# A change to a kernel

A Trainium2 kernel in raw Bass. Each change is traced through the code before it is run; then its result is given, and at the end why.

## The inputs

From the reference program:

~~~python
kernel_name = 'mk_lm_tower_d4_tok_ids512_r4_46eee4'
~~~

The reference program's inputs, by name, type and shape:

~~~text
x: int32 [2, 1024]
L0_tok_feature_table: float32 [121, 37]
L0_tok_special_embed: float32 [4, 128]
L0_tok_W1: float32 [37, 64]
L0_tok_b1: float32 [64]
L0_tok_W2: float32 [64, 128]
L0_tok_b2: float32 [128]
L0_attn_Wq: float32 [128, 128]
L0_attn_bq: float32 [128]
L0_attn_Wk: float32 [128, 128]
L0_attn_bk: float32 [128]
L0_attn_Wv: float32 [128, 128]
L0_attn_bv: float32 [128]
L0_ffn_fc1_w: float32 [512, 128]
L0_ffn_fc1_b: float32 [512]
L0_ffn_fc2_w: float32 [64, 512]
L0_ffn_fc2_b: float32 [64]
L1_attn_w_attn: float32 [128, 1544]
L1_attn_w_proj: float32 [512, 128]
L1_ffn_ln_g: float32 [128]
L1_ffn_ln_b: float32 [128]
L1_ffn_w_r: float32 [8, 128]
L1_ffn_b_r: float32 [8]
L1_ffn_W1: float32 [8, 128, 512]
L1_ffn_b1: float32 [8, 512]
L1_ffn_W2: float32 [8, 512, 128]
L1_ffn_b2: float32 [8, 128]
L2_attn_w_qkv: float32 [384, 128]
L2_attn_w_proj: float32 [128, 128]
L2_attn_b_proj: float32 [128]
L2_ffn_pos_w: float32 [128, 1, 3]
L2_ffn_pos_b: float32 [128]
L2_ffn_qkv_w: float32 [384, 128]
L2_ffn_qkv_b: float32 [384]
L2_ffn_wo_w: float32 [128, 128]
L2_ffn_wo_b: float32 [128]
L3_attn_Lambda_re: float32 [64]
L3_attn_Lambda_im: float32 [64]
L3_attn_B: float32 [64, 128, 2]
L3_attn_C: float32 [128, 64, 2]
L3_attn_D: float32 [128]
L3_attn_log_step: float32 [64]
L3_ffn_gate_w: float32 [128, 16]
L3_ffn_gate_b: float32 [16]
L3_ffn_shared_w1: float32 [128, 192]
L3_ffn_shared_b1: float32 [192]
L3_ffn_shared_w2: float32 [96, 128]
L3_ffn_shared_b2: float32 [128]
L3_ffn_shared_act: float32 [5]
L3_ffn_expert_w1: float32 [16, 128, 192]
L3_ffn_expert_b1: float32 [16, 192]
L3_ffn_expert_w2: float32 [16, 96, 128]
L3_ffn_expert_b2: float32 [16, 128]
L3_ffn_expert_act: float32 [16, 5]
~~~

## The kernel

This version passes the check below. Parts that the changes do not touch are left out, as marked.

~~~python
from contextlib import ExitStack
import numpy as np
import concourse.bass as bass
from concourse import mybir
F32 = mybir.dt.float32
I32 = mybir.dt.int32
ACT = mybir.ActivationFunctionType
ALU = mybir.AluOpType
AX = mybir.AxisListType
P = 128
D = 128
B = 2
# ... lines 13 to 15 left out
CH = S // P
VOC = 121
# ... lines 18 to 21 left out
    def sem(name):
        m.signals.append(nc.alloc_semaphore(prefix + name))
        return m.signals[-1]
# ... lines 25 to 35 left out
RET_H, RET_D = 8, 64
CONST_COLS = {"ident": 128, "interp": 128, "pairmean": 128, "one": 128, "sel8": 8 * 128, "ropecos": S, "ropesin": S,
              "expand": 256, "pid": 1, "lower8": 64, "lower16": 256}
def constants():
    out = {}
    out["ident"] = np.eye(P, dtype=np.float32)
# ... lines 42 to 67 left out
def layernorm(nc, m, name, src, dst, dstT, gain=None, shift=None):
    with ExitStack() as ctx:
# ... lines 70 to 72 left out
        sem = signals(nc, m, f"{name}_")
# ... lines 74 to 104 left out
        def _(pe):
            for t in range(TILES):
                pe.wait_ge(normed, t + 1)
                ins = pe.transpose(ps[:, t // 4, (t % 4) * P:(t % 4 + 1) * P], dst[:, t, :], m.ident)
# ... lines 109 to 111 left out
        def _(act):
            for g in range(TILES // 4):
                act.wait_ge(turned, g + 1)
                out = dstT[:, g * BANK:(g + 1) * BANK]
                if gain is None:
                    act.activation(out, ps[:, g, :], ACT.Copy)
                else:
                    act.activation(out, ps[:, g, :], ACT.Identity, bias=shift, scale=gain)
def load_stage(nc, m, w):
    with ExitStack() as ctx:
        def raw(name, shape, dt=F32):
            return ctx.enter_context(nc.sbuf_tensor(f"raw_{name}", shape, dt))
        sem = signals(nc, m, "")
# ... lines 125 to 172 left out
        def _(act):
            for dst, src in act_loads:
                act.dma_start(dst, src, allow_slow_non_contiguous=True).then_inc(w_turn, 16)
            for i, (_, dst) in enumerate(jobs):
                act.wait_ge(turned, i + 1)
                r, c = dst.shape
                act.activation(dst, ps[0:r, i % 8, 0:c], ACT.Copy).then_inc(copied, 1)
        @block.tensor
        def _(pe):
            pe.wait_ge(w_first, 16 * len(sp_loads))
            for i, (src, dst) in enumerate(jobs):
# ... lines 184 to 188 left out
                pe.transpose(ps[0:r, i % 8, 0:c], src, m.ident[0:c, 0:c]).then_inc(turned, 1)
def stage_l0_tables(nc, m, w):
    with ExitStack() as ctx:
        def sb(name, shape, dt=F32):
            return ctx.enter_context(nc.sbuf_tensor(f"l0_{name}", shape, dt))
        sem = signals(nc, m, "l0_")
# ... lines 195 to 202 left out
        rden = sb("rden", [VOC, B])
# ... lines 204 to 217 left out
        def _(pe):
            pe.transpose(ps_a[0:37, 0:VOC], m.feat[:, :], m.ident[0:VOC, 0:VOC]).then_inc(pe_step, 1)
# ... lines 220 to 226 left out
            pe.transpose(ps_e[:, 0:VOC], emb_n[:, :], m.ident[0:VOC, 0:VOC]).then_inc(pe_step, 1)
# ... lines 228 to 238 left out
            for b in range(B):
                pe.wait_ge(act_step, 8 + b)
                pe.transpose(ps_f[0:VOC, b * VOC:(b + 1) * VOC], prob[:, b, :], m.ident[0:VOC, 0:VOC]).then_inc(pe_step, 1)
# ... lines 242 to 246 left out
        def _(act):
            act.wait_ge(pe_step, 1)
            act.activation(featT[:, :], ps_a[0:37, 0:VOC], ACT.Copy).then_inc(act_step, 1)
            act.wait_ge(pe_step, 2)
            act.activation(m.w1f[:, :], ps_f[:, :], ACT.Copy).then_inc(act_step, 1)
# ... lines 252 to 256 left out
            act.activation(emb_nT[:, :], ps_e[:, 0:VOC], ACT.Copy).then_inc(act_step, 1)
# ... lines 258 to 266 left out
            act.activation(probT[:, :, :].rearrange("p b v -> p (b v)"), ps_f[0:VOC, 0:B * VOC], ACT.Copy).then_inc(act_step, 1)
# ... lines 268 to 288 left out
        def _(dve):
# ... lines 290 to 312 left out
            for b in range(B):
                ins = dve.tensor_scalar(diag[:, b, :], m.ident[0:VOC, 0:VOC], absent[:, b:b + 1], None, ALU.mult)
# ... lines 315 to 324 left out
            for b in range(B):
                att = ps_a[0:VOC, b * 256:b * 256 + D + 1]
                dve.wait_ge(pe_step, 14)
                link(dve.reciprocal(rden[:, b:b + 1], att[:, D:D + 1]))
                link(dve.scalar_tensor_tensor(h1[:, b, :], att[:, 0:D], rden[:, b:b + 1], emb[:, :], ALU.mult, ALU.add))
# ... lines 330 to 334 left out
def stage_l0_ffn(nc, m, w):
    NP = N // 2
    with ExitStack() as ctx:
        def sb(name, shape, dt=F32):
            return ctx.enter_context(nc.sbuf_tensor(f"l0f_{name}", shape, dt))
        sem = signals(nc, m, "l0f_")
# ... lines 341 to 347 left out
        ps_o = ctx.enter_context(nc.psum_tensor("l0f_ps_o", [P, 2, BANK], F32))
# ... lines 349 to 353 left out
        def _(pe):
# ... lines 355 to 375 left out
            for t in range(TILES):
# ... lines 377 to 380 left out
                out = ps_o[:, g % 2, (t % 4) * P:(t % 4 + 1) * P]
# ... lines 382 to 386 left out
        def _(act):
            for b in range(B):
                act.wait_ge(pairs_summed, b + 1)
                act.activation(sT[:, b * BANK:(b + 1) * BANK], ps_s[:, b, :], ACT.Copy).then_inc(pairs_copied, 1)
# ... lines 391 to 396 left out
        def _(dve):
# ... lines 398 to 405 left out
            for g in range(TILES // 4):
                dve.wait_ge(out_ready, g + 1)
                dve.tensor_copy(m.h[:, 4 * g:4 * g + 4, :], ps_o[:, g % 2, :].rearrange("p (t d) -> p t d", t=4)).then_inc(out_done, 1)
# ... lines 409 to 414 left out
        def sb(name, shape, dt=F32):
            return ctx.enter_context(nc.sbuf_tensor(f"l1_{name}", shape, dt))
# ... lines 417 to 426 left out
def l1_gates(nc, m, r):
    with ExitStack() as ctx:
        def sb(name, shape, dt=F32):
            return ctx.enter_context(nc.sbuf_tensor(f"l1g_{name}", shape, dt))
        sem = signals(nc, m, "l1g_")
# ... lines 432 to 441 left out
        def _(pe):
# ... lines 443 to 453 left out
            for t in range(TILES):
                ins = pe.transpose(ps_l[:, 0, t * RET_H:(t + 1) * RET_H], r.LT[:, t * P:(t + 1) * P], m.ident[0:RET_H, 0:RET_H])
# ... lines 456 to 468 left out
        def _(act):
# ... lines 470 to 473 left out
            for t in range(TILES):
                act.wait_ge(v_ready, t + 1)
                act.activation(r.v[:, t, :, 0:RET_D], ps_v[:, t % 2, :].rearrange("p (h d) -> p h d", h=RET_H), ACT.Copy)\
# ... lines 477 to 483 left out
        def _(dve):
# ... lines 485 to 496 left out
            link(dve.reciprocal(w1[:, :], w1[:, :]))
# ... lines 498 to 519 left out
def l1_heads(nc, m, r):
# ... lines 521 to 524 left out
    with ExitStack() as ctx:
        def sb(name, shape, dt=F32):
            return ctx.enter_context(nc.sbuf_tensor(f"l1h_{name}", shape, dt))
        sem = signals(nc, m, "l1h_")
# ... lines 529 to 535 left out
        rden = sb("rden", [P, CH, RET_H])
# ... lines 537 to 558 left out
        def _(pe):
            pe.wait_ge(m.s_wproj1, 16)
            with pe.Fori(0, B) as b:
                def rope(hp):
                    for n in range(4):
                        job, kind, half = 4 * hp + n, n // 2, n % 2
                        cols = slice(kind * HD + hp * P, kind * HD + (hp + 1) * P)
                        x = m.xnT[:, bass.ds(b * S + half * BANK, BANK)]
# ... lines 567 to 570 left out
                def scores(h):
# ... lines 572 to 574 left out
                    pe.nop(nofuse=True)
                    for half in range(2):
                        ins = pe.matmul(wide[:, slot, half * BANK:(half + 1) * BANK], m.sel8[0:8, h * P:(h + 1) * P],
                                        r.LT[:, bass.ds(b * S + half * BANK, BANK)], start=True, stop=True)
# ... lines 579 to 599 left out
                def values(h):
                    pe.wait_ge(diag_ready, b * RET_H + h + 1)
                    pe.wait_ge(off_squared, b * 7 * RET_H + 7 * (h + 1))
                    for g in range(4):
                        y = yps[:, (4 * h + g) % 2, :]
                        pe.wait_ge(y_used, b * YJOBS + max(4 * h + g - 1, 0))
                        for e in range(2):
                            i = 2 * g + e
                            for j in range(i):
                                block_at = OFF[j] + (i - j - 1) * P
                                pe.matmul(y[:, e * 130:e * 130 + 65], sq[:, h % 2, block_at:block_at + P],
                                          r.v[:, bass.ds(b * CH + j, 1), h, :].rearrange("p a d -> p (a d)"), start=(j == 0), stop=(j == i - 1))
                            ins = pe.matmul(y[:, e * 130 + 65:e * 130 + 130], sqd[:, h % 2, i * P:(i + 1) * P],
                                            r.v[:, bass.ds(b * CH + i, 1), h, :].rearrange("p a d -> p (a d)"), start=True, stop=True)
# ... lines 614 to 616 left out
                for g in range(CH // 2):
# ... lines 618 to 621 left out
                    for e in range(2):
                        for c in range(4):
                            ins = pe.transpose(wide[:, slot, e * BANK + c * P:e * BANK + (c + 1) * P],
                                               yn[:, 2 * g + e, c * P:(c + 1) * P], m.ident)
# ... lines 626 to 635 left out
        def _(dve):
            with dve.Fori(0, B) as b:
# ... lines 638 to 646 left out
                def scores(h):
# ... lines 648 to 650 left out
                    dve.tensor_tensor(decay[:, h % 2, :].rearrange("p (i t) -> p i t", i=CH),
                                      wide[:, job % 2, :].rearrange("p (i t) -> p i t", i=CH),
                                      r.Lcol[:, bass.ds(b * CH, CH), h].unsqueeze(2).broadcast_to([P, CH, P]),
                                      ALU.subtract).then_inc(gap_ready, 1)
                    dve.wait_ge(gap_ready, b * RET_H + h + 1)
                    dve.sem_inc(wide_free[job % 2], 1)
                    dve.wait_ge(y_filled, b * YJOBS + 4 * max(h - 1, 0))
                    for j in range(CH - 1):
# ... lines 659 to 661 left out
                        dve.tensor_tensor(sq[:, h % 2, OFF[j]:OFF[j] + width].rearrange("p (i t) -> p i t", t=P),
                                          wide[:, job % 2, 0:width].rearrange("p (i t) -> p i t", t=P),
                                          r.keyfade[:, bass.ds(b, 1), j, j + 1:CH, h].rearrange("p a i -> p (a i)").unsqueeze(2)
                                          .broadcast_to([P, CH - 1 - j, P]), ALU.mult).then_inc(scaled, 1)
                        dve.wait_ge(scaled, b * 7 * RET_H + 7 * h + j + 1)
                        dve.sem_inc(wide_free[job % 2], 1)
# ... lines 668 to 670 left out
                def values(h):
                    for g in range(4):
                        y = yps[:, (4 * h + g) % 2, 0:260].rearrange("p (e k d) -> p e k d", e=2, k=2)
                        dve.wait_ge(y_filled, b * YJOBS + 4 * h + g + 1)
                        fade = r.fade[:, bass.ds(b * CH + 2 * g, 2), h]
# ... lines 676 to 690 left out
                dve.tensor_scalar(rden[:, :, :], yraw[:, :, :, RET_D], 1e-6, None, ALU.max).then_inc(norm_step, 1)
                dve.wait_ge(norm_step, b * 3 + 1)
                dve.reciprocal(rden[:, :, :], rden[:, :, :]).then_inc(norm_step, 1)
                dve.wait_ge(norm_step, b * 3 + 2)
                for i in range(CH):
                    ins = dve.tensor_tensor(yn[:, i, :].rearrange("p (h d) -> p h d", h=RET_H), yraw[:, i, :, 0:RET_D],
                                            rden[:, i, :].unsqueeze(2).broadcast_to([P, RET_H, RET_D]), ALU.mult)
                ins.then_inc(norm_step, 1)
                for g in range(CH // 2):
                    yjob = 4 * RET_H + g
                    dve.wait_ge(y_filled, b * YJOBS + yjob + 1)
                    hh = m.h[:, bass.ds(b * CH + 2 * g, 2), :]
                    dve.tensor_tensor(hh, hh, yps[:, yjob % 2, 0:2 * P].rearrange("p (e d) -> p e d", e=2), ALU.add).then_inc(y_used, 1)
        @block.scalar
        def _(act):
            with act.Fori(0, B) as b:
                def scores(h):
# ... lines 708 to 714 left out
                    act.sem_inc(wide_free[job % 2], 1)
# ... lines 716 to 722 left out
                for g in range(CH // 2):
# ... lines 724 to 726 left out
                    act.activation(yT[:, g % 2, :, :].rearrange("p e n -> p (e n)"), wide[:, job % 2, :], ACT.Copy).then_inc(yT_ready, 1)
                    act.wait_ge(yT_ready, b * 4 + g + 1)
                    act.sem_inc(wide_free[job % 2], 1)
        @block.gpsimd
        def _(pool):
            with pool.Fori(0, B) as b:
# ... lines 733 to 740 left out
                def scores(h):
                    pool.wait_ge(exp_ready, b * RET_H + h + 1)
                    pool.nop(nofuse=True)
# ... lines 744 to 749 left out
def router(nc, m, r, name, E, wrT, lower, extra):
    G = E + extra
    with ExitStack() as ctx:
        def sb(x, shape, dt=F32):
            return ctx.enter_context(nc.sbuf_tensor(f"{name}_{x}", shape, dt))
        sem = signals(nc, m, f"{name}_")
# ... lines 756 to 770 left out
        def _(pe):
# ... lines 772 to 778 left out
            for t in range(TILES):
                ins = pe.transpose(ps_g[0:G, t // 4, (t % 4) * P:(t % 4 + 1) * P], r.gates[:, t, :], m.ident)
# ... lines 781 to 792 left out
        def _(act):
            act.wait_ge(dve_step, 4)
            act.activation(r.gates[:, :, 0:E], lg[:, :, :], ACT.Exp).then_inc(exps, 1)
            for g in range(4):
                act.wait_ge(turned, g + 1)
                act.activation(gT[:, g * BANK:(g + 1) * BANK], ps_g[0:G, g, :], ACT.Copy).then_inc(copied, 1)
        @block.vector
        def _(dve):
# ... lines 801 to 823 left out
            link(dve.reciprocal(mx[:, :], mx[:, :]))
# ... lines 825 to 833 left out
def l1_experts(nc, m, r):
    E, UNITS = 8, 8
    with ExitStack() as ctx:
        def sb(name, shape, dt=F32):
            return ctx.enter_context(nc.sbuf_tensor(f"l1e_{name}", shape, dt))
        sem = signals(nc, m, "l1e_")
# ... lines 840 to 848 left out
        def _(sp):
            with sp.Fori(0, E // 2) as it:
                for k in range(2):
                    e = it * 2 + k
                    sp.wait_ge(down_ready, it * UNITS)
                    sp.dma_start(w1[:, k, :], r.W1_dram[bass.ds(e, 1), :, :].rearrange("e p f -> p (e f)")).then_inc(slot_in[k], 16)
                    sp.dma_start(w2[:, k, :, :], r.W2_dram[bass.ds(e, 1), :, :].rearrange("e (c p) d -> p (e c) d", p=P)).then_inc(slot_in[k], 16)
                    sp.dma_start(b1[:, k, :], r.b1_dram[bass.ds(e, 1), :].rearrange("e (c p) -> p (e c)", p=P),
# ... lines 857 to 892 left out
        def _(dve):
            with dve.Fori(0, E // 2) as it:
                for u in range(UNITS):
                    k, g = u // 4, u % 4
                    dve.wait_ge(down_ready, it * UNITS + u + 1)
                    for t in range(4):
                        hh = m.h[:, 4 * g + t, :]
                        ins = dve.scalar_tensor_tensor(hh, ps_d[:, u % 2, t * P:(t + 1) * P],
                                                       r.gates[:, 4 * g + t, bass.ds(it * 2 + k, 1)], hh, ALU.mult, ALU.add)
# ... lines 902 to 905 left out
        def sb(name, shape, dt=F32):
            return ctx.enter_context(nc.sbuf_tensor(f"l1f_{name}", shape, dt))
# ... lines 908 to 931 left out
def stage_l2_attn(nc, m, w):
    H, HW, ROLL, WIN = 8, 16, 32, 64
    with ExitStack() as ctx:
        def sb(name, shape, dt=F32):
            return ctx.enter_context(nc.sbuf_tensor(f"l2_{name}", shape, dt))
        sem = signals(nc, m, "l2_")
# ... lines 938 to 958 left out
        ps_o = ctx.enter_context(nc.psum_tensor("l2_ps_o", [P, BANK], F32))
        qkv_ready, qkv_in, qk_ready = (sem(x) for x in ("qkv_ready", "qkv_in", "qk_ready"))
        dve_step, exps, o_ready, o_turned, oT_in, moved, yT_in, out_ready, out_used = (
            sem(x) for x in ("dve_step", "exps", "o_ready", "o_turned", "oT_in", "moved", "yT_in", "out_ready", "out_used"))
# ... lines 963 to 965 left out
        def _(pe):
            pe.wait_ge(const_in, 32)
            for b in range(B):
                for g in range(2 * b, 2 * b + 2):
# ... lines 970 to 977 left out
                    pe.wait_ge(o_ready, g + 1)
                    if g >= 1:
                        pe.wait_ge(oT_in, g)
                    for t in range(4):
                        ins = pe.transpose(ps_t[:, t * P:(t + 1) * P], o[:, t, :], m.ident)
# ... lines 983 to 991 left out
                for g in range(2 * b, 2 * b + 2):
                    if g >= 1:
                        pe.wait_ge(out_used, g)
                    for t in range(4):
                        n = (4 * g + t) % CH
                        pe.matmul(ps_o[:, t * P:(t + 1) * P], yT[:, n * P:(n + 1) * P], m.wproj2[:, :], start=True, stop=False)
                        ins = pe.matmul(ps_o[:, t * P:(t + 1) * P], m.one[0:1, :], b_proj[:, :], start=False, stop=True)
                    ins.then_inc(out_ready, 1)
        @block.scalar
        def _(act):
            act.activation(prime[:, :], m.pid, ACT.Exp, scale=-1.0)
            with act.Fori(0, B) as b:
                for half in range(2):
                    g = b * 2 + half
                    act.wait_ge(qkv_ready, g + 1)
                    act.wait_ge(o_ready, g)
                    act.activation(qkv[:, :, :], ps_q[:, :, 0:3 * D], ACT.Copy).then_inc(qkv_in, 1)
# ... lines 1009 to 1012 left out
                    if half == 0:
                        act.activation(oT[:, S - ROLL:S], ps_t[:, 0:ROLL], ACT.Copy)
                        act.activation(oT[:, 0:BANK - ROLL], ps_t[:, ROLL:BANK], ACT.Copy).then_inc(oT_in, 1)
                    else:
                        act.activation(oT[:, BANK - ROLL:S - ROLL], ps_t[:, :], ACT.Copy).then_inc(oT_in, 1)
# ... lines 1018 to 1021 left out
                for h in range(H):
                    act.activation(to[:, 0:15, h, :], of[:, h // 2, h % 2, 0:15, :], ACT.Copy)
                for half in range(2):
                    place = (to[:, 15, 0:4, :] if half == 0 else yT[:, 0:ROLL].rearrange("p (h r) -> p h r", r=8))
                    ins = act.activation(place.rearrange("p (q a) r -> p q a r", a=2), of[:, 2 * half:2 * half + 2, :, 15, :], ACT.Copy)
# ... lines 1027 to 1037 left out
        def _(dve):
            with dve.Fori(0, B) as b:
                for half in range(2):
# ... lines 1041 to 1056 left out
                    link(dve.reciprocal(mx1, mx1))
# ... lines 1058 to 1064 left out
                    dve.sem_inc(o_ready, 1)
                for half in range(2):
                    g = b * 2 + half
                    dve.wait_ge(out_ready, g + 1)
                    hh = m.h[:, bass.ds(g * 4, 4), :]
                    dve.tensor_tensor(hh, hh, ps_o[:, :].rearrange("p (t d) -> p t d", t=4), ALU.add).then_inc(out_used, 1)
TOPK = 16
TH, TW = 8, 16
def stage_l2_ffn(nc, m, w):
    layernorm(nc, m, "ln_l2f", m.h, m.xn, m.xnT)
    with ExitStack() as ctx:
        def sb(name, shape, dt=F32):
            return ctx.enter_context(nc.sbuf_tensor(f"t_{name}", shape, dt))
        r = Core()
        r.xc = sb("xc", [P, N])
        r.v = sb("v", [P, TILES, TH, TW + 1])
        r.wpad = sb("wpad", [P, 2, 2, P])
        r.bpad = sb("bpad", [P, 2, 2])
        r.wo_b = sb("wo_b", [1, D])
        topk_prepare(nc, m, r, w)
        topk_attend(nc, m, r)
def topk_prepare(nc, m, r, w):
    with ExitStack() as ctx:
        def sb(name, shape, dt=F32):
            return ctx.enter_context(nc.sbuf_tensor(f"tp_{name}", shape, dt))
        sem = signals(nc, m, "tp_")
        posw, posb, qkvb = sb("posw", [P, 3]), sb("posb", [P, 1]), sb("qkvb", [1, 3 * D])
        brow = sb("brow", [1, 2, 2, P])
        ps_v = ctx.enter_context(nc.psum_tensor("tp_ps_v", [P, 2, BANK], F32))
        ps_b = ctx.enter_context(nc.psum_tensor("tp_ps_b", [P, BANK], F32))
        loaded, dve_step, pool_step, v_ready, v_done, b_ready = (
            sem(x) for x in ("loaded", "dve_step", "pool_step", "v_ready", "v_done", "b_ready"))
        block = ctx.enter_context(nc.Block())
        @block.sync
        def _(sp):
            sp.dma_start(posw[:, :], w["L2_ffn_pos_w"].rearrange("d a k -> d (a k)")).then_inc(loaded, 16)
            sp.dma_start(posb[:, :], col(w["L2_ffn_pos_b"]), allow_slow_non_contiguous=True).then_inc(loaded, 16)
            sp.dma_start(qkvb[:, :], row(w["L2_ffn_qkv_b"])).then_inc(loaded, 16)
            sp.dma_start(r.wo_b[:, :], row(w["L2_ffn_wo_b"])).then_inc(loaded, 16)
            sp.wait_ge(loaded, 64)
        @block.gpsimd
        def _(pool):
            pool.memset(r.v[:, :, :, TW:TW + 1], 1.0)
            pool.memset(r.wpad[:, :, :, :], 0.0).then_inc(pool_step, 1)
            pool.memset(brow[:, :, :, :], 0.0).then_inc(pool_step, 1)
            pool.wait_ge(loaded, 64)
            pool.wait_ge(pool_step, 2)
            for kind in range(2):
                pool.tensor_copy(r.wpad[:, kind, :, :].rearrange("p g (h x) -> p (g h) x", x=32)[:, :, 0:TW],
                                 m.wqkv3[:, kind, :].rearrange("p (gh d) -> p gh d", d=TW)).then_inc(pool_step, 1)
                pool.tensor_copy(brow[:, kind, :, :].rearrange("p g (h x) -> p (g h) x", x=32)[:, :, 0:TW],
                                 qkvb[:, kind * D:(kind + 1) * D].rearrange("p (gh d) -> p gh d", d=TW)).then_inc(pool_step, 1)
        @block.tensor
        def _(pe):
            pe.wait_ge(pool_step, 6)
            for n in range(4):
                ins = pe.matmul(ps_b[:, n:n + 1], brow[0:1, n // 2, n % 2, :], m.one[0:1, 0:1], start=True, stop=True)
            ins.then_inc(b_ready, 1)
            pe.wait_ge(dve_step, 6)
            for t in range(TILES):
                if t >= 2:
                    pe.wait_ge(v_done, t - 1)
                pe.matmul(ps_v[:, t % 2, 0:D], r.xc[:, t * P:(t + 1) * P], m.wqkv3[:, 2, :], start=True, stop=False)
                pe.matmul(ps_v[:, t % 2, 0:D], m.one[0:1, :], qkvb[:, 2 * D:3 * D], start=False, stop=True).then_inc(v_ready, 1)
        @block.scalar
        def _(act):
            for t in range(TILES):
                act.wait_ge(v_ready, t + 1)
                act.activation(r.v[:, t, :, 0:TW], ps_v[:, t % 2, 0:D].rearrange("p (h d) -> p h d", h=TH), ACT.Copy).then_inc(v_done, 1)
        @block.vector
        def _(dve):
            steps = [0]
            def link(ins):
                steps[0] += 1
                ins.then_inc(dve_step, 1)
                dve.wait_ge(dve_step, steps[0])
            dve.wait_ge(loaded, 64)
            mid = posw[:, 1:2]
            link(dve.tensor_scalar(mid, mid, 1.0, None, ALU.add))
            link(dve.tensor_scalar(r.xc[:, :], m.xnT[:, :], mid, posb[:, 0:1], ALU.mult, ALU.add))
            for b in range(B):
                a, z = b * S, (b + 1) * S
                link(dve.scalar_tensor_tensor(r.xc[:, a + 1:z], m.xnT[:, a:z - 1], posw[:, 0:1], r.xc[:, a + 1:z], ALU.mult, ALU.add))
                link(dve.scalar_tensor_tensor(r.xc[:, a:z - 1], m.xnT[:, a + 1:z], posw[:, 2:3], r.xc[:, a:z - 1], ALU.mult, ALU.add))
            dve.wait_ge(b_ready, 1)
            dve.tensor_copy(r.bpad[:, :, :].rearrange("p a b -> p (a b)"), ps_b[:, 0:4])
def topk_attend(nc, m, r):
    SC = float(D) ** -0.5
    PAIR, FIRST, AHEAD = 2 * TH, 5, 3
    KEPT = 4
    nc.disable_value_cache = True
    with ExitStack() as ctx:
        def sb(name, shape, dt=F32):
# ... lines 1158 to 1177 stand in the diff
        PAIRS = CH // 2
        def sequence(eng, b, step):
            def place(tp):
                return eng.snap(b * (PAIRS * PAIR) + tp * PAIR), eng.snap(b * CH + tp * 2), tp * (2 * P)
            item0, tile0, query0 = place(0)
            for i in range(FIRST):
                step(item0, tile0, query0, i, False)
            with eng.Fori(0, PAIRS - 1) as tp:
                item0, tile0, query0 = place(tp)
                for i in range(FIRST, PAIR + FIRST):
                    step(item0, tile0, query0, i, False)
            item0, tile0, query0 = place(PAIRS - 1)
            for i in range(FIRST, PAIR + FIRST):
                step(item0, tile0, query0, i, True)
        @block.tensor
        def _(pe):
            with pe.Fori(0, B) as b:
                def logits(item0, tile0, i):
                    h, odd, n = i % TH, (i // TH) % 2, item0 + i
                    grp, a = h // 4, 32 * (h % 4)
                    if h == 0:
                        pe.wait_ge(q_in, tile0 + (i // TH + 1))
                    pe.wait_ge(s_free, n + 1)
                    for half in range(2):
                        ins = pe.matmul(ps_s[:, i % 2, half * BANK:(half + 1) * BANK], qs[a:a + TW, odd, grp, :],
                                        kT[a:a + TW, grp, half * BANK:(half + 1) * BANK], start=True, stop=True)
                    ins.then_inc(s_ready, 1)
                def step(item0, tile0, query0, i, last):
                    h, n = i % TH, item0 + i
                    if i < PAIR or not last:
                        pe.wait_ge(kept, n + (KEPT + 1))
                        for j in range(CH):
                            ins = pe.transpose(ps_t[:, j * P:(j + 1) * P], ex[:, i % 4, j * P:(j + 1) * P], m.ident)
# ... lines 1211 to 1220 stand in the diff
                        pe.wait_ge(oT_in, tile + 1)
                        pe.matmul(ps_p[:, 0:P], oT[:, :], m.wo[:, :], start=True, stop=False)
                        pe.matmul(ps_p[:, 0:P], m.one[0:1, :], r.wo_b[:, :], start=False, stop=True).then_inc(out_ready, 1)
# ... lines 1224 to 1233 stand in the diff
                for n in range(8):
                    kind, grp, half = n // 4, (n // 2) % 2, n % 2
                    pe.wait_ge(proj_done, b * 8 + (n + 1))
# ... lines 1237 to 1242 stand in the diff
        @block.scalar
        def _(act):
            def query(tile_rel, query0):
                k = tile_rel % 2
                act.activation(qs[:, k, :, :], qT[:, :, bass.ds(query0 + tile_rel * P, P)], ACT.Copy).then_inc(q_in, 1)
            def all_exp(item0, i):
                act.wait_ge(first_out, item0 + (i + 1))
                act.nop(nofuse=True)
                act.activation(ex[:, i % 4, :], ps_s[:, i % 2, :], ACT.Exp, bias=ntop[:, i % 4:i % 4 + 1], scale=SC).then_inc(s_free, 1)
            def turn(item0, i):
                act.wait_ge(turned, item0 + (i + 1))
                act.activation(exT[:, i % 2, :, :].rearrange("p j q -> p (j q)"), ps_t[:, :], ACT.Copy).then_inc(exT_in, 1)
            def step(item0, tile0, query0, i, last):
                h, n = i % TH, item0 + i
                if i < PAIR or not last:
                    act.wait_ge(left_ready, n + 1)
                    act.activation(left[:, i % 4, :], left[:, i % 4, :], ACT.Exp, bias=ntop[:, i % 4:i % 4 + 1], scale=SC).then_inc(left_exp, 1)
                if 1 <= i <= PAIR or (i > PAIR and not last):
                    turn(item0, i - 1)
                if i + 1 < PAIR or not last:
# ... lines 1263 to 1274 stand in the diff
                    act.wait_ge(proj_ready, b * 8 + n + 1)
                    act.nop(nofuse=True)
# ... lines 1277 to 1282 stand in the diff
                sequence(act, b, step)
        @block.gpsimd
        def _(pool):
            def step(item0, tile0, query0, i, last):
# ... lines 1287 to 1292 stand in the diff
        @block.vector
        def _(dve):
            def step(item0, tile0, query0, i, last):
                h, n, k = i % TH, item0 + i, i % 2
                logits, rest = ps_s[:, k, :], left[:, i % 4, :]
                if i < PAIR or not last:
                    dve.wait_ge(s_ready, n + 1)
                    dve.nop(nofuse=True)
                    dve.max(top[:, k, 0, :], logits).then_inc(dve_step, 1)
                    dve.wait_ge(dve_step, n * 3 + 1)
                    dve.tensor_scalar(ntop[:, i % 4:i % 4 + 1], top[:, k, 0, 0:1], -SC, None, ALU.mult)
                    dve.wait_ge(kept, n + 1)
                    dve.nop(nofuse=True)
                    dve.match_replace(rest, top[:, k, 0, :], logits, -BIG).then_inc(first_out, 1)
                    dve.wait_ge(first_out, n + 1)
                    dve.nop(nofuse=True)
                    dve.max(top[:, k, 1, :], rest).then_inc(dve_step, 1)
                    dve.wait_ge(dve_step, n * 3 + 2)
# ... lines 1311 to 1330 stand in the diff
def stage_l3_attn(nc, m, w):
    ST = 64
    with ExitStack() as ctx:
        def sb(name, shape, dt=F32):
            return ctx.enter_context(nc.sbuf_tensor(f"l3_{name}", shape, dt))
        r = Core()
        r.B, r.C, r.D = sb("B", [ST, D, 2]), sb("C", [P, ST, 2]), sb("D", [P, 1])
        r.par = sb("par", [P, 3])
        r.w1, r.w2, r.v1, r.v2, r.dd = (sb(x, [P, P]) for x in ("w1", "w2", "v1", "v2", "dd"))
        r.cos, r.sin, r.fade = sb("cos", [P, S]), sb("sin", [P, S]), sb("fade", [P, 1])
        r.par_in = signals(nc, m, "l3_")("par_in")
        with nc.Block() as block:
            @block.sync
            def _(sp):
                for half in range(2):
                    for i, name in enumerate(("Lambda_re", "Lambda_im", "log_step")):
                        sp.dma_start(r.par[half * ST:(half + 1) * ST, i:i + 1], col(w["L3_attn_" + name]),
                                     allow_slow_non_contiguous=True).then_inc(r.par_in, 16)
                sp.dma_start(r.B[:, :, :], w["L3_attn_B"]).then_inc(r.par_in, 16)
                sp.dma_start(r.C[:, :, :], w["L3_attn_C"]).then_inc(r.par_in, 16)
                sp.dma_start(r.D[:, :], col(w["L3_attn_D"]), allow_slow_non_contiguous=True).then_inc(r.par_in, 16)
        r.n_par = 9 * 16
        layernorm(nc, m, "ln_l3a", m.h, m.xn, m.xnT)
        ssm_prepare(nc, m, r, ST)
        ssm_run(nc, m, r)
def ssm_prepare(nc, m, r, ST):
    with ExitStack() as ctx:
        def sb(name, shape, dt=F32):
            return ctx.enter_context(nc.sbuf_tensor(f"l3p_{name}", shape, dt))
        small = sb("small", [P, 32])
        names = ("step angle turns r half sh sr c s a b den t1 t2 gr gi magr pc ps").split()
        v = {name: small[:, i:i + 1] for i, name in enumerate(names)}
        power = sb("power", [P, 2, 12])
        tmp = sb("tmp", [P, 2, S // 2])
        bbar = sb("bbar", [ST, 2, D])
        tb = sb("tb", [ST, 2, D])
        x1, x2 = sb("x1", [P, 2, ST]), sb("x2", [P, 2, ST])
        ps_b = ctx.enter_context(nc.psum_tensor("l3p_ps_b", [P, BANK], F32))
        ps_c = ctx.enter_context(nc.psum_tensor("l3p_ps_c", [P, BANK], F32))
        sem = signals(nc, m, "l3p_")
        dve_step, act_step, outs, turned, x_ready = (sem(k) for k in ("dve_step", "act_step", "outs", "turned", "x_ready"))
        TWO_PI = 2.0 * np.pi
        TWO_PI_HI = 6.28125
        ROUND = 12582912.0
        PI_BELOW = 3.1415925
        block = ctx.enter_context(nc.Block())
        @block.scalar
        def _(act):
            act.wait_ge(r.par_in, r.n_par)
            act.activation(v["step"], r.par[:, 2:3], ACT.Exp).then_inc(act_step, 1)
            act.wait_ge(act_step, 1)
            act.activation(r.fade[:, :], r.par[:, 0:1], ACT.Exp, scale=v["step"]).then_inc(act_step, 1)
            act.wait_ge(dve_step, 7)
            act.activation(v["sr"], v["r"], ACT.Sin).then_inc(act_step, 1)
            act.activation(v["sh"], v["half"], ACT.Sin).then_inc(act_step, 1)
            act.wait_ge(turned, 1)
            act.activation(r.w1[:, :], ps_b[:, 0:P], ACT.Copy)
            act.activation(r.w2[:, 0:ST], ps_b[:, ST:2 * ST], ACT.Copy)
            act.activation(r.w2[:, ST:P], ps_b[:, 0:ST], ACT.Copy, scale=-1.0)
            act.activation(r.v1[:, :], ps_c[:, 0:P], ACT.Copy)
            act.activation(r.v2[:, :], ps_c[:, P:2 * P], ACT.Copy)
        @block.gpsimd
        def _(pool):
            pool.wait_ge(r.par_in, r.n_par)
            pool.tensor_scalar(x1[:, 0, :], r.C[:, :, 0], 2.0, None, ALU.mult)
            pool.tensor_scalar(x1[:, 1, :], r.C[:, :, 1], -2.0, None, ALU.mult)
            pool.tensor_scalar(x2[:, 0, :], r.C[:, :, 1], -2.0, None, ALU.mult)
            pool.tensor_scalar(x2[:, 1, :], r.C[:, :, 0], -2.0, None, ALU.mult)
            pool.tensor_scalar(r.dd[:, :], m.ident, r.D[:, 0:1], None, ALU.mult).then_inc(x_ready, 1)
        @block.tensor
        def _(pe):
            pe.wait_ge(x_ready, 1)
            pe.transpose(ps_c[:, 0:P], x1[:, :, :].rearrange("p a s -> p (a s)"), m.ident)
            pe.transpose(ps_c[:, P:2 * P], x2[:, :, :].rearrange("p a s -> p (a s)"), m.ident)
            pe.wait_ge(outs, 1)
            pe.transpose(ps_b[:, 0:ST], bbar[:, 0, :], m.ident[0:ST, 0:ST])
            pe.transpose(ps_b[:, ST:P], bbar[:, 1, :], m.ident[0:ST, 0:ST]).then_inc(turned, 1)
        @block.vector
        def _(dve):
            steps = [0]
# ... lines 1411 to 1425 left out
            link(dve.reciprocal(v["den"], v["den"]))
# ... lines 1427 to 1456 left out
def ssm_run(nc, m, r):
    JOBS = N // BANK
    with ExitStack() as ctx:
        def sb(name, shape, dt=F32):
            return ctx.enter_context(nc.sbuf_tensor(f"l3r_{name}", shape, dt))
        sem = signals(nc, m, "l3r_")
# ... lines 1463 to 1466 left out
        ps_o = ctx.enter_context(nc.psum_tensor("l3r_ps_o", [P, 2, BANK], F32))
        bu_ready, bu_used, z_ready, y_ready, u_ready, v_ready, out_ready, out_used = (
            sem(k) for k in ("bu_ready", "bu_used", "z_ready", "y_ready", "u_ready", "v_ready", "out_ready", "out_used"))
        block = ctx.enter_context(nc.Block())
        @block.tensor
        def _(pe):
# ... lines 1473 to 1478 left out
            for j in range(JOBS):
# ... lines 1480 to 1483 left out
                if j >= 2:
                    pe.wait_ge(out_used, j - 1)
                for t in range(4):
                    c = slice(t * P, (t + 1) * P)
                    pe.matmul(ps_o[:, j % 2, c], u[:, j % 2, c], r.v1[:, :], start=True, stop=False)
                    pe.matmul(ps_o[:, j % 2, c], v[:, j % 2, c], r.v2[:, :], start=False, stop=False)
                    ins = pe.matmul(ps_o[:, j % 2, c], m.xnT[:, j * BANK + t * P:j * BANK + (t + 1) * P], r.dd[:, :], start=False, stop=True)
                ins.then_inc(out_ready, 1)
        @block.vector
        def _(dve):
            def add(j):
                dve.wait_ge(out_ready, j + 1)
                hh = m.h[:, 4 * j:4 * j + 4, :]
                dve.tensor_tensor(hh, hh, ps_o[:, j % 2, :].rearrange("p (t d) -> p t d", t=4), ALU.add).then_inc(out_used, 1)
# ... lines 1498 to 1527 left out
        def sb(name, shape, dt=F32):
            return ctx.enter_context(nc.sbuf_tensor(f"l3f_{name}", shape, dt))
# ... lines 1530 to 1536 left out
        sem = signals(nc, m, "l3f_")
# ... lines 1538 to 1553 left out
def l3_expert_scalars(nc, m, r):
    G = L3_E + 1
    with ExitStack() as ctx:
        size, ex = (ctx.enter_context(nc.sbuf_tensor(f"l3s_{x}", [P, G, 2], F32)) for x in ("size", "ex"))
        ps = ctx.enter_context(nc.psum_tensor("l3s_ps", [P, BANK], F32))
        sem = signals(nc, m, "l3s_")
# ... lines 1560 to 1562 left out
        def _(pe):
            pe.wait_ge(r.s_par, r.n_par)
            pairs = r.raw_b1[:, :].rearrange("e (i two) -> e i two", two=2)
            for k in range(2):
                ins = pe.transpose(ps[0:L3_I, k * G:(k + 1) * G], pairs[:, :, k], m.ident[0:G, 0:G])
# ... lines 1568 to 1597 left out
def l3_experts(nc, m, r, w):
# ... lines 1599 to 1601 left out
    with ExitStack() as ctx:
        def sb(name, shape, dt=F32):
            return ctx.enter_context(nc.sbuf_tensor(f"l3e_{name}", shape, dt))
        sem = signals(nc, m, "l3e_")
# ... lines 1606 to 1619 left out
        def _(sp):
# ... lines 1621 to 1625 left out
            def expert(e):
                return (w["L3_ffn_expert_w1"][bass.ds(e, 1), :, :].rearrange("e p f -> p (e f)"),
                        w["L3_ffn_expert_w2"][bass.ds(e, 1), :, :].rearrange("e p f -> p (e f)"))
# ... lines 1629 to 1665 left out
        def _(act):
            def unit(it, u):
                g, n, e = u % GROUPS, it * UNITS + u, it * 2 + u // GROUPS
                act.wait_ge(u_ready, n + 1)
                act.nop(nofuse=True)
                if g == 0:
                    act.activation(limit[:, (u // GROUPS) % 2, :], r.u_limit[:, bass.ds(e, 1), :].rearrange("p a k -> p (a k)"),
                                   ACT.Copy).then_inc(limit_in, 1)
                act.activation(up_[:, g, :], ps_u[0:L3_I, u % 2, :], ACT.Identity, bias=r.u_bias[:, bass.ds(e, 1)]).then_inc(u_out, 1)
                act.wait_ge(g_clipped, n + 1)
                act.nop(nofuse=True)
                act.activation(sig[:, g, :], gate[:, g, :], ACT.Sigmoid, bias=r.ag_bias[:, bass.ds(e, 1)],
                               scale=r.raw_act[0:L3_I, bass.ds(e, 1), 0]).then_inc(sig_ready, 1)
# ... lines 1679 to 1685 left out
        def _(pool):
            def unit(it, u):
# ... lines 1688 to 1691 left out
                pool.nop(nofuse=True)
# ... lines 1693 to 1700 left out
        def _(dve):
            def clip(it, u):
                g, n, e = u % GROUPS, it * UNITS + u, it * 2 + u // GROUPS
                dve.wait_ge(g_ready, n + 1)
                dve.tensor_scalar(gate[:, g, :], ps_g[0:L3_I, u % 2, :], r.g_high[:, bass.ds(e, 1)], r.g_low[:, bass.ds(e, 1)],
                                  ALU.min, ALU.max).then_inc(g_clipped, 1)
            def hidden(it, u):
                g, n, e = u % GROUPS, it * UNITS + u, it * 2 + u // GROUPS
                dve.wait_ge(sig_ready, n + 1)
                dve.scalar_tensor_tensor(sig[:, g, :], gate[:, g, :], r.g_bias[:, bass.ds(e, 1)], sig[:, g, :], ALU.add, ALU.mult)\
# ... lines 1711 to 1713 left out
                dve.scalar_tensor_tensor(te[:, g, :], up_[:, g, :], r.raw_act[0:L3_I, bass.ds(e, 1), 2], sig[:, g, :],
                                         ALU.add, ALU.mult).then_inc(te_ready, 1)
            def add(it, u):
# ... lines 1717 to 1719 left out
                for t in range(4):
                    hh = m.h[:, 4 * g + t, :]
                    ins = dve.scalar_tensor_tensor(hh, ps_d[:, u % 2, t * P:(t + 1) * P], r.gates[:, 4 * g + t, bass.ds(e, 1)], hh,
                                                   ALU.mult, ALU.add)
                ins.then_inc(down_free, 1)
            dve.sem_inc(down_free, 2)
# ... lines 1726 to 1744 left out
        def sb(name, shape, dt=F32):
            m.__dict__[name] = ctx.enter_context(nc.sbuf_tensor(name, shape, dt))
# ... lines 1747 to 1810 left out
~~~

## The check

Each version is built for the chip and then run in the instruction-level simulator with its race detector on. The run must end, and the outputs must be finite and agree with the reference within bounds. A version can fail by a data race, a semaphore race, a deadlock, NaN or inf, wrong values, a read of memory that it has not written, or a refusal by the build. The simulator fills memory that was never written with NaN and refuses most reads of bytes that still belong to an earlier tile.

## Change 1, to the kernel above

~~~diff
--- before.py
+++ after.py
@@ -1158,20 +1158,23 @@
             return ctx.enter_context(nc.sbuf_tensor(f"ta_{name}", shape, dt))
         sem = signals(nc, m, "ta_")
         qT, kT = sb("qT", [P, 2, S]), sb("kT", [P, 2, S])
+        vseq = sb("vseq", [P, CH, TH, 2 * TW])
         qs = sb("qs", [P, 2, 2, P])
         top, ntop = sb("top", [P, 2, 2, 8]), sb("ntop", [P, 4])
         left = sb("left", [P, 4, S])
         ex = sb("ex", [P, 4, S])
         exT = sb("exT", [P, 2, CH, P])
+        acc = sb("acc", [P, 2, P])
         rden, o, oT = sb("rden", [P, TH]), sb("o", [P, D]), sb("oT", [P, D])
         prime = sb("prime", [P, 1])
         ps_s = ctx.enter_context(nc.psum_tensor("ta_ps_s", [P, 2, S], F32))
         ps_t = ctx.enter_context(nc.psum_tensor("ta_ps_t", [P, S], F32))
         ps_o = ctx.enter_context(nc.psum_tensor("ta_ps_o", [P, BANK], F32))
         ps_p = ctx.enter_context(nc.psum_tensor("ta_ps_p", [P, BANK], F32))
-        proj_ready, proj_done, q_in = sem("proj_ready"), sem("proj_done"), sem("q_in")
+        proj_ready, proj_done, q_in, v_in = sem("proj_ready"), sem("proj_done"), sem("q_in"), sem("v_in")
         s_ready, s_free, first_out, dve_step, left_ready, left_exp, kept, turned, exT_in = (
             sem(x) for x in ("s_ready", "s_free", "first_out", "dve_step", "left_ready", "left_exp", "kept", "turned", "exT_in"))
+        acc_out, acc_turned = sem("acc_out"), sem("acc_turned")
         values_done, rden_ready, o_ready, o_turned, oT_in, out_ready, out_used = (
             sem(x) for x in ("values_done", "rden_ready", "o_ready", "o_turned", "oT_in", "out_ready", "out_used"))
         block = ctx.enter_context(nc.Block())
@@ -1211,10 +1214,16 @@
                         ins.then_inc(turned, 1)
                     if i + AHEAD < PAIR or not last:
                         logits(item0, tile0, i + AHEAD)
+                    if i >= TH and h == 1:
+                        tile = tile0 + (i // TH - 1)
+                        pe.wait_ge(acc_out, tile + 2)
+                        pe.wait_ge(out_used, tile + 1)
+                        for grp in range(2):
+                            ins = pe.transpose(ps_p[:, grp * P:(grp + 1) * P], acc[:, grp, :], m.ident)
+                        ins.then_inc(acc_turned, 1)
                     if i >= TH and h == 2:
                         tile = tile0 + (i // TH - 1)
-                        pe.wait_ge(o_ready, tile + 2)
-                        pe.wait_ge(out_used, tile + 1)
+                        pe.wait_ge(o_ready, tile + 1)
                         pe.transpose(ps_p[:, 0:P], o[:, :], m.ident).then_inc(o_turned, 1)
                     if i >= TH and h == 3:
                         tile = tile0 + (i // TH - 1)
@@ -1224,10 +1233,11 @@
                     if i < PAIR or not last:
                         pe.wait_ge(exT_in, n + 1)
                         if h == 0:
-                            pe.wait_ge(o_ready, tile0 + (i // TH + 1))
+                            pe.wait_ge(acc_out, tile0 + (i // TH + 1))
+                        a, grp = 32 * (h % 4), h // 4
                         for j in range(CH):
-                            ins = pe.matmul(ps_o[:, h * (TW + 1):(h + 1) * (TW + 1)], exT[:, i % 2, j, :],
-                                            r.v[:, bass.ds(b * CH + j, 1), h, :].rearrange("p a d -> p (a d)"), start=(j == 0), stop=(j == CH - 1))
+                            ins = pe.matmul(ps_o[a:a + 2 * TW, grp * P:(grp + 1) * P], vseq[:, j, h, :], exT[:, i % 2, j, :],
+                                            start=(j == 0), stop=(j == CH - 1))
                         if h == TH - 1:
                             ins.then_inc(values_done, 1)
                 pe.wait_ge(out_used, b * CH + 1)
@@ -1237,6 +1247,7 @@
                     pe.matmul(ps_p[:, :], r.wpad[:, kind, grp, :], r.xc[:, bass.ds(b * S + half * BANK, BANK)],
                               start=True, stop=True).then_inc(proj_ready, 1)
                 pe.wait_ge(proj_done, b * 8 + 9)
+                pe.wait_ge(v_in, b + 2)
                 for i in range(AHEAD):
                     logits(pe.snap(b * (PAIRS * PAIR)), pe.snap(b * CH), i)
                 sequence(pe, b, step)
@@ -1263,12 +1274,16 @@
                     all_exp(item0, i + 1)
                 if h == 3 and (i < TH or not last):
                     query(i // TH + 1, query0)
+                if i >= TH and h == 0:
+                    act.wait_ge(values_done, tile0 + i // TH)
+                    act.activation(acc[:, :, :].rearrange("p g q -> p (g q)"), ps_o[:, 0:2 * P], ACT.Copy).then_inc(acc_out, 1)
                 if i >= TH and h == 2:
                     act.wait_ge(o_turned, tile0 + i // TH)
                     act.activation(oT[:, :], ps_p[:, 0:P], ACT.Copy).then_inc(oT_in, 1)
             act.activation(prime[:, :], m.pid, ACT.Exp, scale=-1.0)
             act.sem_inc(proj_done, 1)
             act.sem_inc(s_free, 2)
+            act.sem_inc(acc_out, 1)
             with act.Fori(0, B) as b:
                 for n in range(8):
                     kind, grp, half = n // 4, (n // 2) % 2, n % 2
@@ -1277,6 +1292,10 @@
                     to = (qT, kT)[kind]
                     act.activation(to[:, grp, half * BANK:(half + 1) * BANK], ps_p[:, :], ACT.Identity,
                                    bias=r.bpad[:, kind, grp:grp + 1]).then_inc(proj_done, 1)
+                act.wait_ge(v_in, b + 1)
+                act.nop(nofuse=True)
+                act.activation(vseq[:, :, :, 0:TW + 1], r.v[:, bass.ds(b * CH, CH), :, :],
+                               ACT.Copy).then_inc(v_in, 1)
                 act.wait_ge(proj_done, b * 8 + 9)
                 query(0, 0)
                 all_exp(act.snap(b * (PAIRS * PAIR)), 0)
@@ -1287,6 +1306,7 @@
                 if i < PAIR or not last:
                     pool.wait_ge(left_exp, item0 + (i + 1))
                     pool.tensor_tensor(ex[:, i % 4, :], ex[:, i % 4, :], left[:, i % 4, :], ALU.subtract).then_inc(kept, 1)
+            pool.memset(vseq[:, :, :, :], 0.0).then_inc(v_in, 1)
             pool.sem_inc(kept, KEPT)
             with pool.Fori(0, B) as b:
                 sequence(pool, b, step)
@@ -1311,20 +1331,19 @@
                     dve.nop(nofuse=True)
                     dve.match_replace(rest, top[:, k, 1, :], rest, -BIG).then_inc(left_ready, 1)
                     dve.sem_inc(dve_step, 1)
-                if i >= TH and h == 1:
+                if i >= TH and h == 2:
                     tile = tile0 + (i // TH - 1)
-                    acc = ps_o[:, 0:TH * (TW + 1)].rearrange("p (h d) -> p h d", h=TH)
-                    dve.wait_ge(values_done, tile + 1)
-                    dve.reciprocal(rden[:, :], acc[:, :, TW]).then_inc(rden_ready, 1)
+                    out = ps_p[:, 0:2 * P].rearrange("p (h d) -> p h d", h=TH)
+                    dve.wait_ge(acc_turned, tile + 1)
+                    dve.reciprocal(rden[:, :], out[:, :, TW]).then_inc(rden_ready, 1)
                     dve.wait_ge(rden_ready, tile + 1)
-                    dve.tensor_tensor(o[:, :].rearrange("p (h d) -> p h d", h=TH), acc[:, :, 0:TW],
+                    dve.tensor_tensor(o[:, :].rearrange("p (h d) -> p h d", h=TH), out[:, :, 0:TW],
                                       rden[:, :].unsqueeze(2).broadcast_to([P, TH, TW]), ALU.mult).then_inc(o_ready, 1)
                 if i >= TH and h == 4:
                     tile = tile0 + (i // TH - 1)
                     dve.wait_ge(out_ready, tile + 1)
                     hh = m.h[:, bass.ds(tile, 1), :]
                     dve.tensor_tensor(hh, hh, ps_p[:, 0:P].unsqueeze(1), ALU.add).then_inc(out_used, 1)
-            dve.sem_inc(o_ready, 1)
             dve.sem_inc(out_used, 1)
             with dve.Fori(0, B) as b:
                 sequence(dve, b, step)
~~~

### Trace

1. The hunks, in order.
 - Allocation: adds `vseq` [P, 8, 8, 32], `acc` [P, 2, P], and semaphores `v_in`, `acc_out`, `acc_turned`. No PSUM tensor is added.
 - PE step, h==1: new transposes of `acc` into `ps_p[:, 0:256]`. At h==2 the `o_ready` threshold drops by one and the `out_used` wait moves to h==1.
 - PE values: output becomes `ps_o[a:a+32, grp*P:(grp+1)*P]` with `vseq` stationary and `exT` moving. The h==0 wait is on `acc_out`.
 - PE batch head: waits `v_in` at b+2.
 - ACT step, h==0: copies `ps_o[:, 0:256]` to `acc`; one initial `acc_out` increment.
 - ACT batch head: copies `r.v` into `vseq`, incrementing `v_in`.
 - Pool: memset of `vseq`, incrementing `v_in`.
 - DVE: normalisation moves from h==1 on `ps_o` to h==2 on `ps_p`; the initial `o_ready` increment is removed.

2. Space. `vseq` costs 8*8*32*4 = 8192 B and `acc` 1024 B per partition. The total rests partly on left-out allocations, so no sum can be formed. The printed buffers of this stage (16 KiB each for `left` and `ex`, 16 KiB for `qT` and `kT`, 8 KiB for `exT`, and so on) come to about 70 KiB with the additions, and the longer-lived `h`, `xn`, `xnT`, `xc`, `v` are about 8 KiB each. That is not near the usable limit of about 208 KiB. PSUM stays at 4+2+1+1 = 8 banks. Three more semaphores are taken from `signals`, whose body is partly left out.

3. Is the new matmul legal and does it compute the right thing? `vseq[:, j, h, :]` is [128 keys, 32], `exT[:, i % 2, j, :]` is [128 keys, 128 queries], so the output is [32, 128]. Starts a = 0, 32, 64, 96 are the column-tile positions that the Trainium skill's TensorE page allows. The output is 128 fp32 columns in one bank. Head 5: a=32, grp=1, columns 128 to 255, partitions 32 to 63. Eight heads fill all of `ps_o[:, 0:256]`, so ACT reads nothing unwritten.

4. Does `start=True` of head 4 harm head 0? Both are in quadrant 0 of the same bank. The skill's PSUM page says that `first_mm` clears written-bits over bank × quadrant, and not data. Head 0's eight-matmul group has ended by head 4, since each step runs j=0..7 without another `ps_o` group between. Head 0's data stays.

5. Who writes `vseq` before PE reads it? Pool's `memset(vseq...)` sets all 32 columns to zero, `v_in`=1. ACT at b=0 waits `v_in` ≥ 1, then writes columns 0 to 16 and `v_in` becomes 2. PE at b=0 waits for 2. At b=1 ACT waits for 2, already met by its own copy; that copy makes 3, and PE waits for 3. Columns 17 to 31 remain zero, so no NaN enters. Shapes match: [P, 8, 8, 17] on both sides, three free dims. `r.v` was filled by `topk_prepare`, in an earlier block, its 17th column being 1.0.

6. Could different increments meet a `v_in` wait? ACT's first increment is behind its wait on Pool's only increment, so the order is fixed: Pool 1, ACT 2, ACT 3. Each threshold has a single source.

7. Does ACT at b=1 overwrite `vseq` while PE still reads batch 0? In the last pair of b=0, tile0=6, step i=16 on ACT waits `values_done` ≥ 6+2 = 8. That increment rides on the last matmul of tile 7, and the skill says that matmuls complete in program order. All batch-0 reads are finished. Closed by `act.wait_ge(values_done, tile0 + i // TH)`.

8. `acc_out` counts. Initial value 1. PE i=0, tile0=0: waits 1, met. ACT i=8 copies tile 0: value 2. PE values i=8 wait 0+1+1 = 2. PE h==1, i=9: tile=0, waits 2. Middle trip, tp=1, tile0=2: i=16 on PE waits 2+3 = 5; ACT has then copied tiles 0 to 3, giving 5. b=1, i=0: waits 9 = 1+8. So PE never overwrites `ps_o` before ACT has read it, and the two engines do not meet in that bank.

9. Is there a cycle around tile 0's end? ACT step 8 does the left exp of 8, `turn(7)`, `all_exp(9)`, then waits `values_done` ≥ 1.
 - PE values 7 need `exT_in` ≥ 8, which `turn(7)` gave. PE step 7's `logits(10)` needs `s_free` ≥ 11, which is 2 plus exps 0 to 8; `all_exp(8)` ran in ACT step 7.
 - `all_exp(9)` needs DVE step 9's first match_replace; DVE steps 8 and 9 do not wait on tile work.
 - PE step 8: `logits(11)` needs `s_free` ≥ 12, given by `all_exp(9)`. Values 8 need the copy (ACT step 8) and `exT_in` ≥ 9 (ACT step 9).
 - PE step 9: `logits(12)` needs exp 10, issued in ACT step 9 after `first_out` 11, raised in DVE step 10 before its tile work. Then `acc_out` ≥ 2 is met and `acc_turned` becomes 1.
 - DVE step 10 waits `acc_turned` ≥ 1 only after its own `left_ready`. It then raises `o_ready`.

10. PE step 10. `logits(13)` needs exp 11, which needs DVE step 11, which follows DVE step 10, which needs only PE step 9. Then `o_ready` ≥ 1 and the `o` transpose. ACT step 10 performs `all_exp(11)` before waiting on `o_turned`, so PE is released first. No ring closes. With `last`, i=16 to 20 skip logits and values, but the tile branches run for tile0+1: copy at 16, turn at 17, normalise at 18, project at 19, add at 20.

11. The removed initial `o_ready`. Its former waits were tile+2 at h==2 and tile0+i//TH+1 at h==0. The first is now tile+1, the second was replaced by `acc_out`. DVE raises one per tile, so tile 0 waits 1 and tile 15 waits 16. The counts agree.

12. `ps_p` is now shared by more accesses. For tile t: PE transposes `acc` after `out_used` ≥ t+1 (initial 1 plus t adds), so the previous add is read out. DVE reads after `acc_turned`. PE overwrites columns 0 to 127 with the `o` transpose only after `o_ready`, carried by the last DVE read; `rden_ready` was waited before it. ACT reads after `o_turned`, PE projects after `oT_in`, DVE adds after `out_ready`. At b=1, `out_used` ≥ 9 guards the projections and `proj_done` ≥ 17 guards what follows them. The bank has one user at a time.

13. Is `acc`, with one buffer, overwritten early? ACT writes tile 1 at i=16. At i=10 ACT waited `o_turned`, which PE raises after `o_ready`, which DVE raises after `acc_turned`. Hence the transposes had read `acc`.

14. Layout after the turn. `acc[:, grp, :]` has rows 32*(h%4)+d; turned, column grp*128+32*(h%4)+d = 32h+d. The rearrange with h=8 gives d=32, column 16 the sum and 0 to 15 the values. `o` takes [P, 8, 16] with one PSUM input and `rden` in SBUF, a legal DVE form. Sums come from the ones column, so the reciprocal has the same denominator as before. Pool touches only SBUF.

15. Weighing. No fault appears in values, counts or order. The riskiest new access is the b=1 overwrite of `vseq`, closed by ACT's `values_done` wait in step 7; next is the triple use of `ps_p`, closed by `o_ready` and `out_used`. What remains is the unseen semaphore and space totals. The forecast is a pass.

Verdict before the run: it passes the check (chance of passing: 88 in 100).

### Result

The version passed the check.

## Why change 1 passed

A near version read memory that it had not written, or went out of bounds:

~~~text
RuntimeError: Attempt to read data for psum tensor ta_ps_o (id: 36) accessed memory that's potentially conflicting with
  - l1r_ps_b (line 761, 
~~~

From that version to this one:

~~~diff
--- before.py
+++ after.py
@@ -1159,5 +1159,5 @@
         sem = signals(nc, m, "ta_")
         qT, kT = sb("qT", [P, 2, S]), sb("kT", [P, 2, S])
-        vseq = sb("vseq", [P, CH, TH, TW + 1])
+        vseq = sb("vseq", [P, CH, TH, 2 * TW])
         qs = sb("qs", [P, 2, 2, P])
         top, ntop = sb("top", [P, 2, 2, 8]), sb("ntop", [P, 4])
@@ -1237,5 +1237,5 @@
                         a, grp = 32 * (h % 4), h // 4
                         for j in range(CH):
-                            ins = pe.matmul(ps_o[a:a + TW + 1, grp * P:(grp + 1) * P], vseq[:, j, h, :], exT[:, i % 2, j, :],
+                            ins = pe.matmul(ps_o[a:a + 2 * TW, grp * P:(grp + 1) * P], vseq[:, j, h, :], exT[:, i % 2, j, :],
                                             start=(j == 0), stop=(j == CH - 1))
                         if h == TH - 1:
@@ -1248,5 +1248,5 @@
                               start=True, stop=True).then_inc(proj_ready, 1)
                 pe.wait_ge(proj_done, b * 8 + 9)
-                pe.wait_ge(v_in, b + 1)
+                pe.wait_ge(v_in, b + 2)
                 for i in range(AHEAD):
                     logits(pe.snap(b * (PAIRS * PAIR)), pe.snap(b * CH), i)
@@ -1293,5 +1293,7 @@
                     act.activation(to[:, grp, half * BANK:(half + 1) * BANK], ps_p[:, :], ACT.Identity,
                                    bias=r.bpad[:, kind, grp:grp + 1]).then_inc(proj_done, 1)
-                act.activation(vseq[:, :, :, :].rearrange("p j h d -> p j (h d)"), r.v[:, bass.ds(b * CH, CH), :, :].rearrange("p j h d -> p j (h d)"),
+                act.wait_ge(v_in, b + 1)
+                act.nop(nofuse=True)
+                act.activation(vseq[:, :, :, 0:TW + 1], r.v[:, bass.ds(b * CH, CH), :, :],
                                ACT.Copy).then_inc(v_in, 1)
                 act.wait_ge(proj_done, b * 8 + 9)
@@ -1305,4 +1307,5 @@
                     pool.wait_ge(left_exp, item0 + (i + 1))
                     pool.tensor_tensor(ex[:, i % 4, :], ex[:, i % 4, :], left[:, i % 4, :], ALU.subtract).then_inc(kept, 1)
+            pool.memset(vseq[:, :, :, :], 0.0).then_inc(v_in, 1)
             pool.sem_inc(kept, KEPT)
             with pool.Fori(0, B) as b:
~~~

The place most easily broken is the copy of `ps_o[:, 0:2 * P]` into `acc`: ACT reads all 128 partitions, and the `acc` transposes read them again. In this kernel, where these matmuls alone write `ps_o`, each head must therefore fill a whole 32-row strip. The line that does it is `pe.matmul(ps_o[a:a + 2 * TW, ...], vseq[:, j, h, :], ...)`: with TW = 16 it writes 32 rows at a = 0, 32, 64, 96, so four heads cover 128 partitions in each of two column groups.

The near version wrote `ps_o[a:a + TW + 1, ...]`, 17 rows a strip, leaving rows 17 to 31 of every strip unwritten by this tensor. Its message refuses a read of `ta_ps_o` as memory that still conflicts with the earlier `l1r_ps_b`; the read is likely ACT's copy, the only reader of `ps_o` in the changed code.

Widening the output needs 32 stationary columns, hence `vseq` of 2 * TW, and its 15 spare columns need a value. `pool.memset(vseq[:, :, :, :], 0.0).then_inc(v_in, 1)` gives it, ordered before ACT's copy by `act.wait_ge(v_in, b + 1)` and before PE by `pe.wait_ge(v_in, b + 2)`. The deciding rule, that the simulator refuses most reads of bytes still belonging to an earlier tensor, comes from the check and the message.

On a chip. No chip run of this version is shown, and a pass in the simulator leaves that open.

The trace in hindsight. Steps 3 and 5 decided it: eight heads fill `ps_o[:, 0:256]`, and the spare `vseq` columns are zero before PE reads. Step 15 ranks the batch-1 overwrite of `vseq` as riskiest; the near version's run points to step 3's coverage instead.

Step 2 says "the longer-lived `h`, `xn`, `xnT`, `xc`, `v` are about 8 KiB each": `r.v` is 16 * 8 * 17 * 4 = 8704 B, which "about" covers, and the printed buffers of the stage come to 16 + 8 + 2 + 16 + 16 + 8 + 1 + 1 KiB and a little, about 68 KiB, so "about 70 KiB" holds. No count fails on recounting.

The space and semaphore totals rested on left-out lines; the build settles both.

To carry over. When a matmul's output moves to 32-row strips of a PSUM tensor that is then read over all partitions, check that each output fills its whole strip, and that the padding columns of the stationary operand are written and ordered before the first matmul.
